# A change to a kernel

A Trainium2 kernel in raw Bass. Each change is traced through the code before it is run; then its result is given, and at the end why.

## The inputs

From the reference program:

~~~python
kernel_name = 'mk_flamingo_gated_d2_seqx_r8_1b9f37'
~~~

The reference program's inputs, by name, type and shape:

~~~text
x: float32 [16, 128, 256]
ctx_1024: float32 [16, 128, 128]
mask_BxS2_bf1: bool [16, 128]
g_xattn: float32 [2]
g_ffn: float32 [2]
L0_xattn_Wq: float32 [256, 2048]
L0_xattn_Wk: float32 [128, 2048]
L0_xattn_Wv: float32 [128, 2048]
L0_xattn_Wo: float32 [2048, 256]
L0_xattn_gq: float32 [128]
L0_xattn_gk: float32 [128]
L0_ffn_gate_W_packed: int32 [2048, 128]
L0_ffn_gate_scales: float32 [2048, 8]
L0_ffn_up_W_packed: int32 [2048, 128]
L0_ffn_up_scales: float32 [2048, 8]
L0_ffn_down_W_packed: int32 [256, 1024]
L0_ffn_down_scales: float32 [256, 64]
L1_xattn_Wq: float32 [256, 2048]
L1_xattn_Wk: float32 [128, 1024]
L1_xattn_Wv: float32 [128, 1024]
L1_xattn_Wo: float32 [2048, 256]
L1_ffn_W_router: float32 [8, 256]
L1_ffn_W_sgate: float32 [1, 256]
L1_ffn_Ws_gate_up: float32 [256, 1408]
L1_ffn_Ws_down: float32 [704, 256]
L1_ffn_We_gate_up: float32 [8, 256, 352]
L1_ffn_We_down: float32 [8, 176, 256]
~~~

## The kernel

This version passes the check below. Parts that the changes do not touch are left out, as marked.

~~~python
from contextlib import ExitStack
import concourse.bass as bass
from concourse import mybir
F32 = mybir.dt.float32
F32R = mybir.dt.float32r
I32 = mybir.dt.int32
U8 = mybir.dt.uint8
ALU = mybir.AluOpType
ACT = mybir.ActivationFunctionType
AX = mybir.AxisListType
P = 128
B = 16
D = 256
KD = D // P
H = 16
GB = 4
G = B // GB
N = GB * P
QH = 4
NQ = H // QH
EPS = 1e-5
MASKED = -float(2 ** 100)
SKV = 8
I_SH, I_MOE, E = 704, 176, 8
NF0 = 2048
NF1 = I_SH + E * I_MOE
def f32(ap):
    return ap.bitcast(F32)
class Core:
    def __init__(self, nc, ctx):
        self.nc, self.ctx = nc, ctx
# ... lines 32 to 36 left out
        self.bank = [ctx.enter_context(nc.psum_tensor(f"bank{i}", [P, N], F32)) for i in range(8)]
        self.sems = []
    def sem(self, name):
        self.sems.append(self.nc.alloc_semaphore(name))
        return self.sems[-1]
# ... lines 42 to 45 left out
    def sb(self, name, shape, dt=F32):
        return self.ctx.enter_context(self.nc.sbuf_tensor(name, shape, dt))
def three_pass(nc, out, w, x, start, stop):
    nc.tensor.matmul(out, w[0], x[0], start=start, stop=False)
    nc.tensor.matmul(out, w[0], x[1], start=False, stop=False)
    return nc.tensor.matmul(out, w[1], x[0], start=False, stop=stop)
def moments(nc, dve, m, bn, mv, sem):
# ... lines 53 to 56 left out
    nc.vector.tensor_tensor(mv[:, 4, :], dev_e, dev_o, ALU.add).then_inc(sem("halves_ready"), 1)
    dve.wait_ge(sem("halves_ready"), m * 2 + 1)
    nc.vector.tensor_scalar(mv[:, 0, :], mv[:, 2, :], 0.5, None, ALU.mult)
    nc.vector.scalar_tensor_tensor(out=mv[:, 5, :], in0=mv[:, 3, :], scalar=0.25, in1=mv[:, 3, :], op0=ALU.mult, op1=ALU.mult)
    nc.vector.tensor_scalar(mv[:, 6, :], mv[:, 4, :], 1.0 / D, EPS, ALU.mult, ALU.add).then_inc(sem("halves_ready"), 1)
# ... lines 62 to 68 stand in the diff
    with ExitStack() as ctx:
        graw = ctx.enter_context(nc.sbuf_tensor("graw", [P, 4], F32))
        loaded = core.sem("gates_loaded")
# ... lines 72 to 74 left out
        with nc.Block() as block:
            @block.sync
            def _(sp):
# ... lines 78 to 82 left out
                sp.wait_ge(x_loaded, 16 * G)
# ... lines 84 to 96 left out
def prepare_attention(nc, core, layer, Wq, Wk, Wv, Wo, w, extra):
# ... lines 98 to 102 left out
    with ExitStack() as ctx:
        def sb(name, shape, dt=F32):
            return ctx.enter_context(nc.sbuf_tensor(f"{name}_p{layer}", shape, dt))
        def sem(name):
            return core.sem(f"{name}_p{layer}")
        q_raw = sb("q_raw", [P, KD, H * P])
        k_raw = sb("k_raw", [P, kv * P])
# ... lines 110 to 113 left out
        filled, hi_done, drained = sem("bank_filled"), sem("hi_done"), sem("bank_drained")
        if layer == 1:
            q_t = sb("q_t", [P, H, KD, P])
            k_t = sb("k_t", [P, kv, P])
# ... lines 118 to 127 stand in the diff
                sp.dma_start(v_raw[:, :], Wv).then_inc(loaded_v, 16)
                sp.dma_start(o_raw[:, :, :], Wo.rearrange("(h d) e -> d h e", d=P)).then_inc(loaded_o, 16)
                sp.dma_start(q_raw[:, :, :], Wq.rearrange("(k c) n -> c k n", c=P)).then_inc(loaded_q, 16)
                sp.dma_start(k_raw[:, :], Wk).then_inc(loaded_k, 16)
                if layer == 1:
                    sp.dma_start(ctx_raw[:, :, :], extra["ctx"].rearrange("b s c -> s b c")).then_inc(loaded_c, 16)
# ... lines 134 to 137 left out
            def _(pe):
                for n, (kind, i) in enumerate(units):
                    out = core.bank[n % 8]
                    if n >= 8:
                        pe.wait_ge(drained, n - 7)
# ... lines 143 to 159 left out
                    elif kind == "vo":
                        if i == 0:
                            pe.wait_ge(loaded_o, 16)
                            pe.wait_ge(drained, n_t)
# ... lines 164 to 166 left out
                    else:
                        for a in range(4):
                            h, k = divmod(4 * i + a, KD)
                            last = nc.tensor.matmul(out[:, a * P:(a + 1) * P], q_t[:, h, k, :], k_t[:, h // rep, :], start=True, stop=True)
                    last.then_inc(filled, 1)
# ... lines 172 to 179 stand in the diff
            @block.scalar
            def _(act):
                if layer == 0:
                    act.wait_ge(loaded_q, 16)
                    for k in range(KD):
                        nc.scalar.activation(w["q"][0][:, k, :], q_raw[:, k, :], ACT.Copy).then_inc(hi_done, 1)
                    act.wait_ge(loaded_k, 16)
                    nc.scalar.activation(w["k"][0][:, :], k_raw[:, :], ACT.Copy).then_inc(hi_done, 1)
                for n, (kind, i) in enumerate(units):
                    act.wait_ge(filled, n + 1)
                    if kind == "v_t":
# ... lines 191 to 196 stand in the diff
                        nc.scalar.activation(target(kind, i, 0), bank_view(n, kind), ACT.Copy).then_inc(hi_done, 1)
            @block.vector
            def _(dve):
                done = 0
                if layer == 0:
# ... lines 202 to 208 left out
                else:
                    nc.vector.memset(f32(w["bias"][:, :]), 0.0).then_inc(zeroed, 1)
                    dve.wait_ge(loaded_m, 32)
                    dve.wait_ge(zeroed, 1)
                    nc.vector.tensor_scalar(w["bias"][0:1, :], maskrow[:, :], 1.0, -MASKED, ALU.subtract, ALU.mult)
                    nc.vector.tensor_copy(w["mask_col"][:, :], maskcol8[:, :])
                    nc.vector.memset(f32(w["bias_row"][:, :]), 0.0).then_inc(zeroed, 1)
                    dve.wait_ge(zeroed, 2)
                    nc.vector.memset(f32(w["bias_row"][0:1, :]), 1.0)
                for n, (kind, i) in enumerate(units):
                    if n < n_t:
                        continue
                    done += 1
                    dve.wait_ge(hi_done, done)
# ... lines 223 to 256 stand in the diff
        def sb(name, shape, dt=F32):
            return ctx.enter_context(nc.sbuf_tensor(f"{name}_a{L}", shape, dt))
        def pair(name, shape):
            return [sb(f"{name}_{p}", shape, F32R) for p in ("hi", "lo")]
        sems = {}
        def sem(name):
# ... lines 263 to 278 stand in the diff
        nmax = sb("nmax", [P, 2, QH])
        nbias = sb("nbias", [P, 2, QH])
# ... lines 281 to 295 stand in the diff
        root = float(P) ** -0.5
        def quads(g, j):
            return g * NQ + j
        def nth(per, m, i):
            return m * per + (i + 1)
        def round_of(name, g, j):
            if name in PROJ:
                return quads(g, j + 1)
            if name in NEXT:
                return g + 1
            if name in ("OUT", "E"):
# ... lines 307 to 326 stand in the diff
            with emit.engine.Fori(0, G - 1) as g:
                for s in orders["body"]:
# ... lines 329 to 336 stand in the diff
                def load(g):
                    src = ctx_dram[bass.ds(g * GB, GB)].rearrange("b s c -> s b c")
                    sp.dma_start(ctx_raw[:, :, :], src).then_inc(sem("ctx_loaded"), 16)
                load(0)
                with sp.Fori(1, G) as g:
                    sp.wait_ge(sem("cn_ready"), g)
                    load(g)
            @block.tensor
            def _(pe):
# ... lines 346 to 360 stand in the diff
                    if name in RING:
                        bank = bank_free(part, g, (name, i, j))
                    if name == "X":
                        if i == 0:
                            pe.wait_ge(sem("xn_ready"), m + 1)
                        for b in range(GB):
                            last = nc.tensor.transpose(bank[:, b * P:(b + 1) * P], xn[:, b, i * P:(i + 1) * P], core.ident[:, :])
                    elif name == "CT":
                        if i == 0:
                            pe.wait_ge(sem("ctx_loaded"), m * 16 + 16)
                        for a in range(2):
# ... lines 372 to 384 stand in the diff
                                              k == 0, k == KD - 1)
                    elif name == "KT":
                        pe.wait_ge(sem("kh_ready"), nth(4, m, i))
# ... lines 388 to 415 stand in the diff
                        pe.wait_ge(sem("probs_scaled"), nth(4, m, i))
                        for h in range(QH):
                            last = nc.tensor.transpose(t_bank[:, h * P:(h + 1) * P], probs[:, i % 2, h, :], core.ident[:, :])
# ... lines 419 to 442 stand in the diff
                            pe.wait_ge(sem("out_read"), 2 * g + 2 + credit("out_read"))
                        for a in range(2):
                            for e in range(KD):
                                last = nc.tensor.transpose(bank[:, (a * KD + e) * P:(a * KD + e + 1) * P],
                                                           out_sb[:, e, (2 * i + a) * P:(2 * i + a + 1) * P], core.ident[:, :])
                    else:
                        return
                    last.then_inc(filled[name], 1)
                step.engine = pe
# ... lines 452 to 479 stand in the diff
                            last = nc.scalar.activation(probs[:, i % 2, h, :], s_bank[i % 2][:, h * P:(h + 1) * P], ACT.Exp,
                                                        bias=nbias[:, i % 2, h:h + 1], scale=scale, accum_out=den[:, i % 2, h:h + 1])
                        last.then_inc(sem("exp_done"), 1)
                    elif name == "T":
                        act.wait_ge(sem("t_filled"), nth(4, m, i))
# ... lines 485 to 493 stand in the diff
                        if L == 0:
                            act.wait_ge(sem("ctx_loaded"), m * 16 + 16)
                            src = ctx_raw
                        else:
# ... lines 498 to 511 stand in the diff
                    if name == "LNA":
                        for b in range(GB):
                            nc.vector.bn_stats(bn[:, b, :], flat(core.x[:, bass.ds(m * GB + b, 1), :])).then_inc(sem("stats_ready"), 1)
                        moments(nc, dve, m, bn, mv, sem)
                    elif name == "LNB":
                        dve.wait_ge(sem("rstd_ready"), m + 1)
                        for b in range(GB):
                            last = nc.vector.tensor_scalar(xn[:, b, :], flat(core.x[:, bass.ds(m * GB + b, 1), :]), mv[:, 0, b:b + 1],
# ... lines 520 to 547 stand in the diff
                        if L == 0 and i == 0:
                            dve.wait_ge(sem("q_norm_ready"), m + 1)
                        dve.wait_ge(sem("max_ready"), nth(4, m, i))
                        if L == 0:
# ... lines 552 to 555 left out
                    elif name == "R":
                        dve.wait_ge(sem("exp_done"), nth(4, m, i))
                        nc.vector.reciprocal(rden[:, i % 2, :], den[:, i % 2, :]).then_inc(sem("rden_ready"), 1)
                    elif name == "T":
                        dve.wait_ge(sem("pt_hi_ready"), nth(4, m, i))
# ... lines 561 to 568 stand in the diff
                            mask = w["mask_col"][:, bass.ds(m * GB, GB)].unsqueeze(2).to_broadcast([P, GB, P])
                            nc.vector.tensor_tensor(cm[:, :, :], ctx_raw[:, :, :], mask, ALU.mult).then_inc(sem("ctx_masked"), 1)
                        dve.wait_ge(sem("cn_hi_ready"), m + 1)
                        src = ctx_raw if L == 0 else cm
                        nc.vector.tensor_tensor(flat(cn[1][:, :, :]), flat(src[:, :, :]), f32(flat(cn[0][:, :, :])),
                                                ALU.subtract).then_inc(sem("cn_ready"), 1)
                    elif name == "E":
# ... lines 576 to 584 stand in the diff
            def _(pool):
                def step(part, g, name, i, j):
                    m = round_of(name, g, j)
                    if name == "LNA":
                        pool.wait_ge(sem("moments_ready"), m + 1)
                        nc.gpsimd.tensor_tensor(rstd[:, :], mv[:, 1, :], core.half[:, 0:GB], ALU.pow).then_inc(sem("rstd_ready"), 1)
                    elif name == "R":
                        pool.wait_ge(sem("rden_ready"), nth(4, m, i))
                        scale = rden[:, i % 2, :].unsqueeze(2).to_broadcast([P, QH, P])
                        nc.gpsimd.tensor_tensor(probs[:, i % 2, :, :], probs[:, i % 2, :, :], scale, ALU.mult).then_inc(sem("probs_scaled"), 1)
                    elif name == "KN":
                        pool.wait_ge(sem("k_ss_ready"), m + 1)
# ... lines 597 to 608 stand in the diff
def flamingo(nc, a, out):
    with ExitStack() as whole:
        core = Core(nc, whole)
        setup_stage(nc, core, a["x"], a["g_xattn"], a["g_ffn"])
        for layer in range(2):
            with ExitStack() as ctx:
                def pair(name, shape):
                    return [ctx.enter_context(nc.sbuf_tensor(f"{name}_{p}{layer}", shape, F32R)) for p in ("hi", "lo")]
                def sb(name, shape, dt=F32):
                    return ctx.enter_context(nc.sbuf_tensor(f"{name}{layer}", shape, dt))
                w = {"q": pair("wq", [P, KD, H * P]), "vo": pair("wvo", [P, H, D])}
                if layer == 0:
                    w["k"] = pair("wk", [P, H * P])
# ... lines 622 to 628 stand in the diff
                prepare_attention(nc, core, layer, a[f"L{layer}_xattn_Wq"], a[f"L{layer}_xattn_Wk"], a[f"L{layer}_xattn_Wv"],
                                  a[f"L{layer}_xattn_Wo"], w, {"ctx": a["ctx_1024"], "mask": a["mask_BxS2_bf1"]})
                attention(nc, core, layer, w, a["ctx_1024"])
            feed_forward(nc, core, layer, a, out)
# ... lines 633 to 648 left out
def dequantise_stage(nc, core, packed, scales, targets):
    CH = 1024
    chunks = [(m, half) for m in range(3) for half in range(2)]
    with ExitStack() as ctx:
        def sb(name, shape, dt=F32):
            return ctx.enter_context(nc.sbuf_tensor(f"{name}_dq", shape, dt))
        def sem(name):
            return core.sem(f"{name}_dq")
        words = [sb(f"words{m}", [P, 2 * CH], I32) for m in range(3)]
        scale = [sb(f"scale{m}", [P, P]) for m in range(3)]
# ... lines 659 to 662 left out
        step_done, ready, filled, hi_done, drained = (sem(n) for n in ("step_done", "ready", "filled", "hi_done", "drained"))
        units = [(c, u) for c in range(len(chunks)) for u in range(4)]
        with nc.Block() as block:
# ... lines 666 to 676 left out
            def _(sp):
                for m in range(3):
                    sp.dma_start(words[m][:, :], packed[m]).then_inc(loaded[m], 16)
                    sp.dma_start(scale[m][:, :], scales[m]).then_inc(loaded[m], 16)
            @block.gpsimd
            def _(pool):
                for c, (m, half) in enumerate(chunks):
# ... lines 684 to 686 left out
                    nc.gpsimd.tensor_tensor(v, v, sc, ALU.mult).then_inc(ready, 1)
            @block.vector
            def _(dve):
# ... lines 690 to 694 left out
                def split(n):
                    c, u = units[n]
                    dve.wait_ge(hi_done, n + 1)
                    nc.vector.tensor_tensor(target(c, u, 1), view(n), f32(target(c, u, 0)), ALU.subtract).then_inc(drained, 1)
                for c, (m, half) in enumerate(chunks):
                    dve.wait_ge(loaded[m], 32)
                    if c >= 2:
                        dve.wait_ge(filled, 4 * (c - 1))
# ... lines 703 to 718 left out
            def _(pe):
                for n, (c, u) in enumerate(units):
                    pe.wait_ge(ready, c + 1)
                    if n >= 8:
                        pe.wait_ge(drained, n - 7)
# ... lines 724 to 726 left out
                    last.then_inc(filled, 1)
            @block.scalar
            def _(act):
                for n, (c, u) in enumerate(units):
                    act.wait_ge(filled, n + 1)
                    nc.scalar.activation(target(c, u, 0), view(n), ACT.Copy).then_inc(hi_done, 1)
def split_stage(nc, core, a, w):
    NT = w["gate"][0].shape[2] // P
    with ExitStack() as ctx:
        def sb(name, shape, dt=F32):
            return ctx.enter_context(nc.sbuf_tensor(f"{name}_sp", shape, dt))
        def sem(name):
            return core.sem(f"{name}_sp")
# ... lines 740 to 744 left out
        zeroed, owned, hi_done, filled, router_zero = sem("zeroed"), sem("owned"), sem("hi_done"), sem("filled"), sem("router_zero")
        full, tail = divmod(I_SH, P)
        with nc.Block() as block:
            @block.sync
            def _(sp):
# ... lines 750 to 761 left out
                sp.dma_start(d_raw[0:rest % P, NT - 1, :], experts[E * I_MOE - rest % P:E * I_MOE]).then_inc(loaded_d, 16)
                sp.wait_ge(router_zero, 1)
                sp.dma_start(router[0:1, :], a["L1_ffn_W_sgate"]).then_inc(loaded_r, 16)
                sp.dma_start(router[1:1 + E, :], a["L1_ffn_W_router"]).then_inc(loaded_r, 16)
# ... lines 766 to 786 left out
            def _(pe):
# ... lines 788 to 790 left out
                last.then_inc(filled, 1)
            @block.scalar
            def _(act):
                act.wait_ge(loaded, 16 * 6)
                for k in range(KD):
                    for s, name in enumerate(("gate", "up")):
                        nc.scalar.activation(w[name][0][:, k, 0:NF1], raw[s][:, k, :], ACT.Copy).then_inc(hi_done, 1)
                act.wait_ge(loaded_d, 16 * 5)
                nc.scalar.activation(flat(w["down"][0][:, :, :]), flat(d_raw[:, :, :]), ACT.Copy).then_inc(hi_done, 1)
# ... lines 800 to 818 left out
def feed_forward(nc, core, layer, a, out_dram):
    L = layer
    NT = (NF0 if L == 0 else NF1 + P - 1) // P
    LAG = 2
    with ExitStack() as ctx:
        def sb(name, shape, dt=F32):
            return ctx.enter_context(nc.sbuf_tensor(f"{name}_f{L}", shape, dt))
        def pair(name, shape):
            return [sb(f"{name}_{p}", shape, F32R) for p in ("hi", "lo")]
        sems = {}
        def sem(name):
            if name not in sems:
                sems[name] = core.sem(f"{name}_f{L}")
            return sems[name]
# ... lines 833 to 850 left out
        xt = pair("xt", [P, KD, B * P])
        xn = sb("xn", [P, GB, D])
# ... lines 853 to 855 left out
        out_sb = sb("out_sb", [P, KD, N])
# ... lines 857 to 867 left out
        out_t, misc, g_bank, u_bank = core.bank[0:2], core.bank[2:4], core.bank[4:6], core.bank[6:8]
        nxt = [("LNA", 0), ("LNB", 0), ("X", 0), ("X", 1)]
        if L == 1:
            nxt += [("RT", 0), ("RTT", 0), ("FT", 0)]
        at = {3: nxt[:1], 5: nxt[1:2], 6: nxt[2:4], 8: nxt[4:5], 9: nxt[5:6], 12: nxt[6:7]}
        def group_order(last):
            order = []
            for i in range(NT):
                order += [("GU", i)] + ([("F", i)] if L == 1 else []) + [("A", i)] + ([("D", i - LAG)] if i >= LAG else [])
                if not last:
                    order += at.get(i, [])
            return order + [("FLUSH", 0)] + [("D", i) for i in range(NT - LAG, NT)] + [("OUT", 0), ("E", 0), ("E", 1)]
        orders = {"start": nxt, "body": group_order(False), "last": group_order(True)}
        per = {"X": 2, "RT": 1, "RTT": 1, "FT": 1, "F": NT, "E": 2}
        NEXT_STEPS = ("LNA", "LNB", "X", "RT", "RTT", "FT")
        filled = {n: sem(f"{n.lower()}_filled") for n in per if L == 1 or n in ("X", "E")}
        released = {n: sem(f"{n.lower()}_released") for n in filled}
        rings = {}
        for part, order in orders.items():
            ring = [s for s in order if s[0] in per]
            shift = len(ring) % 2 if part == "start" else 0
            rings[part] = ring, {s: (n + shift) % 2 for n, s in enumerate(ring)}
        assert len(rings["body"][0]) % 2 == 0
        def nth(n, m, i):
            return m * n + (i + 1)
        def round_of(name, g):
            return g + 1 if name in NEXT_STEPS else g
# ... lines 895 to 902 left out
        with nc.Block() as block:
# ... lines 904 to 912 left out
            def _(pe):
                def bank_free(part, g, step):
                    ring, slots = rings[part]
# ... lines 916 to 926 left out
                def step(part, g, name, i):
# ... lines 928 to 951 left out
                        pe.wait_ge(sem("h_ready"), g * NT + i + 1 + credit("h_ready"))
                        if i == 0:
                            pe.wait_ge(sem("out_read"), 2 * g + credit("out_read"))
# ... lines 955 to 961 left out
                            pe.wait_ge(sem("out_read"), 2 * g + 2 + credit("out_read"))
# ... lines 963 to 985 left out
            def _(act):
# ... lines 987 to 989 left out
                def step(part, g, name, i):
# ... lines 991 to 994 left out
                        nc.scalar.activation(xt[0][:, i, bass.ds(m * N, N)], bank[:, :], ACT.Copy).then_inc(sem("x_hi_ready"), 1)
# ... lines 996 to 1005 left out
                            nc.scalar.activation(out_sb[:, e, :], out_t[e][:, :], ACT.Copy).then_inc(sem("out_read"), 1)
# ... lines 1007 to 1017 left out
                act.sem_inc(sem("out_read"), 1)
# ... lines 1019 to 1058 left out
                    nc.vector.tensor_tensor(hs[1][:, s, :], hid[:, i % 2, :], f32(hs[0][:, s, :]), ALU.subtract).then_inc(sem("h_ready"), 1)
# ... lines 1060 to 1073 left out
                        dve.wait_ge(sem("x_hi_ready"), nth(2, m, i))
# ... lines 1075 to 1077 left out
                        dve.wait_ge(sem("h_ready"), g * NT + max(i - 1, 0) + credit("h_ready"))
# ... lines 1079 to 1097 left out
                dve.sem_inc(released["E"], 1)
                dve.sem_inc(sem("h_ready"), 1)
# ... lines 1100 to 1131 left out
~~~

## The check

Each version is built for the chip and then run in the instruction-level simulator with its race detector on. The run must end, and the outputs must be finite and agree with the reference within bounds. A version can fail by a data race, a semaphore race, a deadlock, NaN or inf, wrong values, a read of memory that it has not written, or a refusal by the build. The simulator fills memory that was never written with NaN and refuses most reads of bytes that still belong to an earlier tile. The race detector takes semaphore waits and drains, with what follows from them, as order. Queue order serves between TensorE's matmuls and transposes, except in the row-tile case below; on another engine it does not order a compute instruction's write after an earlier compute instruction's read, whatever the distance. It also counts as data races, when nothing orders them, two engines on one PSUM bank and 32-partition quadrant, reads included; two matmuls from different row tiles of one tiling mode into one bank and quadrant; and two Pool instructions in which different Q7 cores both read or both write the same 16 partitions, the cores being counted from each operand's start partition. A wait on an engine's compute instruction covers its earlier compute instructions. Most reads of SBUF or PSUM bytes last written under another tensor's name are refused, padding included.

## Change 1, to the kernel above

~~~diff
--- before.py
+++ after.py
@@ -62,7 +62,7 @@
     dve.wait_ge(sem("halves_ready"), m * 2 + 2)
     nc.vector.tensor_tensor(mv[:, 1, :], mv[:, 6, :], mv[:, 5, :], ALU.add).then_inc(sem("moments_ready"), 1)
 def credit(name):
-    return 1 if name in ("E", "K", "pc_ready", "out_read", "h_ready") else 0
+    return {"k_summed": 2, "E": 1, "pc_ready": 1, "out_read": 1, "h_ready": 1}.get(name, 0)
 def flat(ap):
     return ap.rearrange("p a b -> p (a b)")
 def setup_stage(nc, core, x, g_xattn, g_ffn):
@@ -118,10 +118,10 @@
             ctx_raw, maskrow, maskcol8 = sb("ctx_raw", [P, B, P]), sb("maskrow", [1, B * P], U8), sb("maskcol8", [P, B], U8)
             loaded_c, loaded_m, zeroed = sem("loaded_c"), sem("loaded_m"), sem("zeroed")
         units = [("v_t", i) for i in range(nv_t)] + [("q_t", i) for i in range(nq_t)] + [("k_t", i) for i in range(nk_t)]
+        if layer == 1:
+            units += [("ctx", i) for i in range(G)]
         n_t = len(units)
-        units += [("vo", i) for i in range(H // 2)]
-        if layer == 1:
-            units += [("ctx", i) for i in range(G)] + [("m", i) for i in range(KD * H // 4)]
+        units += [("vo", i) for i in range(H // 2)] + ([("m", i) for i in range(KD * H // 4)] if layer else [])
         with nc.Block() as block:
             @block.sync
             def _(sp):
@@ -172,8 +172,6 @@
             def target(kind, i, part):
                 if kind == "vo":
                     return flat(w["vo"][part][:, 2 * i:2 * i + 2, :])
-                if kind == "ctx":
-                    return w["ctx_t"][part][:, i * N:(i + 1) * N]
                 return w["q"][part].rearrange("p k (h c) -> p h k c", c=P)[:, 2 * i:2 * i + 2, :, :]
             def bank_view(n, kind):
                 return core.bank[n % 8][:, :].rearrange("p (h k c) -> p h k c", h=2, k=KD) if kind == "m" else core.bank[n % 8][:, :]
@@ -191,6 +189,8 @@
                         nc.scalar.activation(flat(v_t[:, 4 * i:4 * i + 4, :]), core.bank[n % 8][:, :], ACT.Copy).then_inc(drained, 1)
                     elif kind == "q_t":
                         nc.scalar.activation(q_t[:, 2 * i:2 * i + 2, :, :].rearrange("p h k c -> p (h k c)"), core.bank[n % 8][:, :], ACT.Copy).then_inc(drained, 1)
+                    elif kind == "ctx":
+                        nc.scalar.activation(w["ctx_t"][:, i * N:(i + 1) * N], core.bank[n % 8][:, :], ACT.Copy).then_inc(drained, 1)
                     elif kind == "k_t":
                         nc.scalar.activation(flat(k_t[:, 4 * i:4 * i + 4, :]), core.bank[n % 8][:, :], ACT.Copy).then_inc(drained, 1)
                     else:
@@ -223,34 +223,40 @@
                     nc.vector.tensor_tensor(target(kind, i, 1), bank_view(n, kind), f32(target(kind, i, 0)),
                                             ALU.subtract).then_inc(drained, 1)
 def quad_order(layer, j):
-    nxt = [("X", 0), ("X", 1)] + ([("CT", 0), ("CT", 1)] if layer == 0 else [])
-    first = [("S", 0), ("S", 1)] + ([("W", j - 1)] if j else []) + ([("LNB", 0)] + nxt if j == NQ - 1 else [])
-    lna = [("LNA", 0)] if j == NQ - 2 else []
+    lna = [("LNA", 0)] if j == 2 else []
+    lnb = [("LNB", 0)] if j == 2 else []
+    ct = [("CT", 0), ("CT", 1)] if j == 2 and layer == 0 else []
+    x = [("X", 0), ("X", 1)] if j == 3 else []
+    out = [("OUT", 0)] if j == NQ else []
+    e0, e1 = ([("E", 0)], [("E", 1)]) if j == NQ else ([], [])
+    cn = [("CN", 0)] if j == NQ - 1 else []
     if layer == 0:
-        return first + [("K", 0), ("R", 0), ("K", 1), ("T", 0), ("K", 2), ("R", 1), ("K", 3), ("KN", 0), ("S", 2), ("C", 0),
-                        ("Q", 0), ("T", 1), ("KH", 0), ("Q", 1), ("R", 2), ("S", 3), ("KH", 1), ("KT", 0), ("C", 1), ("T", 2),
-                        ("KH", 2), ("Q", 2), ("KT", 1), ("KH", 3), ("C", 2), ("R", 3), ("Q", 3), ("T", 3), ("KT", 2)] + lna + [
-                        ("KT", 3), ("SSQ", 0), ("C", 3)]
-    return first + [("R", 0), ("Q", 0), ("T", 0), ("R", 1), ("S", 2), ("C", 0), ("Q", 1), ("T", 1), ("R", 2), ("S", 3),
-                    ("C", 1), ("Q", 2), ("T", 2), ("R", 3), ("C", 2), ("Q", 3), ("T", 3)] + lna + [("C", 3)]
-def start_order(layer):
-    if layer == 0:
-        return ([("LNA", 0), ("LNB", 0), ("X", 0), ("X", 1), ("CT", 0), ("CT", 1)] + [("K", b) for b in range(4)] + [("KN", 0)]
-                + [("KH", b) for b in range(4)] + [("Q", b) for b in range(4)] + [("KT", b) for b in range(4)] + [("SSQ", 0), ("CN", 0)])
-    return [("LNA", 0), ("LNB", 0), ("X", 0), ("X", 1)] + [("Q", b) for b in range(4)] + [("CN", 0)]
+        return ([("EX", 0), ("S", 1), ("K", 0), ("R", 0), ("W", 0), ("EX", 1), ("K", 1), ("T", 0), ("W", 1), ("R", 1), ("K", 2), ("C", 0)]
+                + x + lna + [("S", 2), ("K", 3), ("T", 1), ("EX", 2), ("W", 2), ("KN", 0), ("Q", 0), ("C", 1), ("R", 2), ("W", 3)] + out
+                + [("KH", 0), ("S", 3), ("Q", 1), ("T", 2), ("EX", 3), ("KH", 1)] + e0 + [("Q", 2), ("KH", 2), ("C", 2), ("R", 3)] + e1
+                + [("Q", 3), ("KT", 0), ("KH", 3), ("SSQ", 0)] + lnb + [("KT", 1), ("T", 3), ("KT", 2), ("KT", 3), ("S", 4), ("C", 3)] + cn + ct)
+    return ([("EX", 0), ("S", 1), ("W", 0), ("R", 0)] + x + [("Q", 0), ("EX", 1), ("T", 0), ("W", 1), ("R", 1), ("C", 0)] + lna
+            + [("Q", 1), ("S", 2), ("W", 2), ("T", 1), ("EX", 2), ("W", 3)] + out + [("R", 2), ("C", 1), ("S", 3)] + e0
+            + [("T", 2)] + e1 + [("Q", 2), ("EX", 3), ("R", 3), ("Q", 3), ("C", 2)] + lnb + [("T", 3), ("S", 4), ("C", 3)] + cn)
 NEXT = ("LNA", "LNB", "X", "CT", "CN")
 PROJ = ("K", "KN", "KH", "Q", "KT", "SSQ")
 RING = ("X", "CT", "K", "Q", "KT", "SSQ", "E")
-def group_order(layer, last):
-    out = []
-    for j in range(NQ):
-        for name, i in quad_order(layer, j):
-            if last and (name in NEXT or (name in PROJ and j == NQ - 1)):
-                continue
-            out.append((name, i, j))
+def orders_of(layer):
+    def quad(j):
+        return [(name, i, j) for name, i in quad_order(layer, j)]
     j = NQ - 1
-    out += [("W", j, j), ("OUT", 0, j)] + ([] if last else [("CN", 0, j)]) + [("E", 0, j), ("E", 1, j)]
-    return out
+    if layer == 0:
+        first = ([("LNA", 0), ("LNB", 0), ("CT", 0), ("CT", 1)] + [("K", b) for b in range(GB)] + [("X", 0), ("X", 1), ("KN", 0)]
+                 + [("KH", b) for b in range(GB)] + [("Q", b) for b in range(GB)] + [("SSQ", 0)] + [("KT", b) for b in range(GB)])
+    else:
+        first = [("LNA", 0), ("LNB", 0), ("X", 0), ("X", 1)] + [("Q", b) for b in range(QH)]
+    start = [(name, i, j) for name, i in first + [("S", 4), ("CN", 0)]]
+    start += [s for s in quad(NQ) if s[0] not in ("W", "OUT", "E")]
+    body = quad(1) + quad(2) + quad(3) + quad(4)
+    last = [s for s in quad(1) + quad(2) if s[0] not in NEXT]
+    last += [s for s in quad(3) if s[0] not in NEXT + PROJ and s[:2] != ("S", 4)]
+    last += [("W", h, NQ) for h in range(QH)] + [("OUT", 0, NQ), ("E", 0, NQ), ("E", 1, NQ)]
+    return {"start": start, "body": body, "last": last}
 def attention(nc, core, layer, w, ctx_dram):
     L = layer
     with ExitStack() as ctx:
@@ -263,16 +269,14 @@
             if name not in sems:
                 sems[name] = core.sem(f"{name}_a{L}")
             return sems[name]
-        q = pair("q", [P, 2, QH, N])
+        q = sb("q", [P, 2, QH, N])
         probs = sb("probs", [P, 2, QH, P])
         pt = pair("pt", [P, QH * P])
-        pc = pair("pc", [P, GB, QH, P])
+        pc = pair("pc", [P, 2, GB, QH, P])
         xt = pair("xt", [P, KD, N])
         cn = pair("cn", [P, GB, P])
         ctx_raw = sb("ctx_raw", [P, GB, P])
-        q_sq = sb("q_sq", [P, QH, N])
-        xn = q_sq[:, 2:4, :].rearrange("p a (t d) -> p (a t) d", d=D)
-        out_sb = q_sq[:, 0:2, :]
+        out_sb = sb("out_sb", [P, KD, N])
         bn = sb("bn", [P, GB, 6])
         mv = sb("mv", [P, 7, GB])
         rstd = sb("rstd", [P, GB])
@@ -281,15 +285,18 @@
         den = sb("den", [P, 2, QH])
         rden = sb("rden", [P, 2, QH])
         if L == 0:
+            q_sq = sb("q_sq", [P, QH, N])
+            xn = q_sq[:, 2:4, :].rearrange("p a (t d) -> p (a t) d", d=D)
             k_raw = sb("k_raw", [P, GB, QH * P])
-            k_sq = sb("k_sq", [P, QH * P])
-            kt = pair("kt", [P, GB, QH * P])
+            k_sq = sb("k_sq", [P, 2, QH * P])
+            kt = sb("kt", [P, GB, QH * P])
             ct = pair("ct", [P, GB, P])
             k_ss = sb("k_ss", [P, GB * QH])
             k_r = sb("k_r", [P, GB * QH])
             q_ss = sb("q_ss", [P, GB * QH])
             q_r = sb("q_r", [P, 2, GB * QH])
         else:
+            xn = sb("xn", [P, GB, D])
             cm = sb("cm", [P, GB, P])
         out_t = core.bank[0:2]
         proj_bank, s_bank, t_bank, c_bank = core.bank[2:4], core.bank[4:6], core.bank[6], core.bank[7]
@@ -307,20 +314,16 @@
                 return g
             return quads(g, j)
         per = {"X": 2, "CT": 2, "K": 4, "Q": 4, "KT": 4, "SSQ": 1, "E": 2}
-        released = {n: sem(f"{n.lower()}_released") for n in per}
         filled = {n: sem(f"{n.lower()}_filled") for n in per}
-        hi_ready = {n: sem(f"{n.lower()}_hi_ready") for n in ("X", "CT", "Q", "KT")}
-        body = [s for s in group_order(L, False) if s[0] in RING]
-        assert len(body) % 2 == 0
-        def bank_slots(order, start):
-            slots, n = {}, 0
+        released = {"X": sem("x_split"), "CT": sem("ct_split"), "K": sem("k_copied"), "Q": sem("q_copied"), "KT": sem("kt_copied"),
+                    "SSQ": sem("ssq_copied"), "E": sem("x_updated")}
+        orders = orders_of(L)
+        rings = {}
+        for part, order in orders.items():
             ring = [s for s in order if s[0] in RING]
-            shift = len(ring) % 2 if start else 0
-            for n, s in enumerate(ring):
-                slots[s] = (n + shift) % 2
-            return ring, slots
-        orders = {"start": [(n, i, NQ - 1) for n, i in start_order(L)], "body": group_order(L, False), "last": group_order(L, True)}
-        rings = {k: bank_slots(o, k == "start") for k, o in orders.items()}
+            shift = len(ring) % 2 if part == "start" else 0
+            rings[part] = ring, {s: (n + shift) % 2 for n, s in enumerate(ring)}
+        assert len(rings["body"][0]) % 2 == 0 and rings["start"][0][-2:] == rings["body"][0][-2:]
         def walk(emit):
             for s in orders["start"]:
                 emit("start", -1, *s)
@@ -329,8 +332,6 @@
                     emit("body", g, *s)
             for s in orders["last"]:
                 emit("last", G - 1, *s)
-        def scores_done(g, j, b):
-            return nth(4, quads(g, j), b)
         with nc.Block() as block:
             @block.sync
             def _(sp):
@@ -346,15 +347,11 @@
                 def bank_free(part, g, step):
                     ring, slots = rings[part]
                     at = ring.index(step)
-                    if at >= 2:
-                        n, i, j = ring[at - 2]
-                        pe.wait_ge(released[n], nth(per[n], round_of(n, g, j), i) + credit(n))
-                    elif part != "start":
-                        pe.wait_ge(released["E"], g * 2 + credit("E"))
-                        if L == 0:
-                            pe.wait_ge(released["SSQ"], nth(1, quads(g, 0), 0))
-                        else:
-                            pe.wait_ge(released["Q"], nth(4, quads(g, 0), 3))
+                    if at < 2 and part == "start":
+                        return proj_bank[slots[step]]
+                    before, gb = (ring, g) if at >= 2 else (rings["body"][0], g - 1)
+                    n, i, j = before[at - 2]
+                    pe.wait_ge(released[n], nth(per[n], round_of(n, gb, j), i))
                     return proj_bank[slots[step]]
                 def step(part, g, name, i, j):
                     m = round_of(name, g, j)
@@ -372,13 +369,13 @@
                             last = nc.tensor.transpose(bank[:, a * P:(a + 1) * P], ctx_raw[:, 2 * i + a, :], core.ident[:, :])
                     elif name == "K":
                         if i % 2 == 0:
-                            pe.wait_ge(released["CT"], nth(2, g + (1 if j == NQ - 1 else 0), i // 2))
+                            pe.wait_ge(sem("ct_split"), nth(2, g + (j + 1) // NQ, i // 2))
                         t = (j + 1) % NQ
                         cols = slice(t * QH * P, (t + 1) * QH * P)
                         last = three_pass(nc, bank[:, :], [c[:, i, :] for c in ct], [k[:, cols] for k in w["k"]], True, True)
                     elif name == "Q":
                         if i == 0:
-                            pe.wait_ge(released["X"], nth(2, g + (1 if j == NQ - 1 else 0), 1))
+                            pe.wait_ge(sem("x_split"), nth(2, g + (j + 1) // NQ, 1))
                         h = (j + 1) % NQ * QH + i
                         for k in range(KD):
                             last = three_pass(nc, bank[:, :], [a[:, k, h * P:(h + 1) * P] for a in w["q"]], [a[:, k, :] for a in xt],
@@ -388,28 +385,26 @@
                         for h in range(QH):
                             last = nc.tensor.transpose(bank[:, h * P:(h + 1) * P], k_raw[:, i, h * P:(h + 1) * P], core.ident[:, :])
                     elif name == "SSQ":
+                        pe.wait_ge(sem("q_squared"), nth(4, m, QH - 1))
                         for b in range(GB):
                             for h in range(QH):
                                 last = nc.tensor.matmul(bank[:, b * QH + h:b * QH + h + 1], q_sq[:, h, b * P:(b + 1) * P], core.ones[:, :],
                                                         start=True, stop=True)
                     elif name == "S":
+                        j, i = j + i // GB, i % GB
                         if i == 0:
+                            pe.wait_ge(sem("q_copied"), nth(4, quads(g, j), 3))
                             if L == 0:
-                                pe.wait_ge(released["SSQ"], m + 1)
-                            else:
-                                pe.wait_ge(released["Q"], nth(4, m, 3))
+                                pe.wait_ge(sem("kt_copied"), nth(4, quads(g, j), 3))
                         bank = s_bank[i % 2]
                         if L == 1:
-                            keys = [a[:, bass.ds((g * GB + i) * P, P)] for a in w["ctx_t"]]
-                            bias = w["bias"][:, bass.ds((g * GB + i) * P, P)]
+                            batch = (g + j // NQ) * GB + i
+                            bias = w["bias"][:, bass.ds(batch * P, P)].unsqueeze(1).to_broadcast([P, QH, P])
+                            nc.tensor.matmul(bank[:, :], w["bias_row"][:, :], bias, start=True, stop=False)
+                            keys = w["ctx_t"][:, bass.ds(batch * P, P)]
                         for h in range(QH):
-                            out = bank[:, h * P:(h + 1) * P]
-                            queries = [a[:, j % 2, h, i * P:(i + 1) * P] for a in q]
-                            if L == 0:
-                                last = three_pass(nc, out, queries, [a[:, i, h * P:(h + 1) * P] for a in kt], True, True)
-                            else:
-                                nc.tensor.matmul(out, w["bias_row"][:, :], bias, start=True, stop=False)
-                                last = three_pass(nc, out, queries, keys, False, True)
+                            last = nc.tensor.matmul(bank[:, h * P:(h + 1) * P], q[:, j % 2, h, i * P:(i + 1) * P],
+                                                    kt[:, i, h * P:(h + 1) * P] if L == 0 else keys, start=L == 0, stop=L == 0 or h == QH - 1)
                         last.then_inc(sem("s_filled"), 1)
                         return
                     elif name == "T":
@@ -419,24 +414,23 @@
                         last.then_inc(sem("t_filled"), 1)
                         return
                     elif name == "C":
-                        if i == 0 and j == 0:
-                            pe.wait_ge(sem("cn_ready"), g + 1)
+                        if i == 0 and j == NQ:
+                            pe.wait_ge(sem("cn_ready"), g + 2)
                         pe.wait_ge(sem("pt_ready"), nth(4, m, i))
                         pe.wait_ge(sem("pc_ready"), m * 4 + i + credit("pc_ready"))
                         last = three_pass(nc, c_bank[:, :], [a[:, i, :] for a in cn], [a[:, :] for a in pt], True, True)
                         last.then_inc(sem("c_filled"), 1)
                         return
                     elif name == "W":
-                        pe.wait_ge(sem("pc_ready"), nth(4, quads(g, i), GB - 1) + credit("pc_ready"))
                         if i == 0:
+                            pe.wait_ge(sem("pc_ready"), nth(4, m - 1, GB - 1) + credit("pc_ready"))
+                        if i == 0 and j == 1:
                             pe.wait_ge(sem("out_read"), 2 * g + credit("out_read"))
-                        for h in range(QH):
-                            hh = i * QH + h
-                            for e in range(KD):
-                                last = three_pass(nc, out_t[e][:, :], [a[:, hh, e * P:(e + 1) * P] for a in w["vo"]],
-                                                  [a[:, :, h, :] for a in pc], hh == 0, hh == H - 1)
-                        if i == NQ - 1:
-                            last.then_inc(sem("out_filled"), 1)
+                        hh = (j - 1) * QH + i
+                        for e in range(KD):
+                            last = three_pass(nc, out_t[e][:, :], [a[:, hh, e * P:(e + 1) * P] for a in w["vo"]],
+                                              [a[:, (j - 1) % 2, :, i, :] for a in pc], hh == 0, hh == H - 1)
+                        last.then_inc(sem("w_done"), 1)
                         return
                     elif name == "E":
                         if i == 0:
@@ -452,28 +446,27 @@
                 walk(step)
             @block.scalar
             def _(act):
-                def hi(name, m, i, out, in_, scale=1.0):
-                    act.wait_ge(filled[name], nth(per[name], m, i))
-                    nc.scalar.activation(out, in_, ACT.Copy, scale=scale).then_inc(hi_ready[name], 1)
                 def step(part, g, name, i, j):
                     m = round_of(name, g, j)
                     bank = proj_bank[rings[part][1][(name, i, j)]] if name in RING else None
+                    if name in ("X", "CT", "KT") or name == "Q" and L == 1:
+                        act.wait_ge(filled[name], nth(per[name], m, i))
                     if name == "X":
-                        hi(name, m, i, xt[0][:, i, :], bank[:, :])
+                        nc.scalar.activation(xt[0][:, i, :], bank[:, :], ACT.Copy).then_inc(sem("x_hi_ready"), 1)
                     elif name == "CT":
-                        hi(name, m, i, flat(ct[0][:, 2 * i:2 * i + 2, :]), bank[:, 0:2 * P])
+                        nc.scalar.activation(flat(ct[0][:, 2 * i:2 * i + 2, :]), bank[:, 0:2 * P], ACT.Copy).then_inc(sem("ct_hi_ready"), 1)
                     elif name == "KT":
-                        hi(name, m, i, kt[0][:, i, :], bank[:, :], w["gain"][:, 0:1])
+                        nc.scalar.activation(kt[:, i, :], bank[:, :], ACT.Copy, scale=w["gain"][:, 0:1]).then_inc(sem("kt_copied"), 1)
+                    elif name == "Q" and L == 0:
+                        act.wait_ge(sem("q_copied"), nth(4, m, i))
+                        nc.scalar.activation(q_sq[:, i, :], q[:, (j + 1) % 2, i, :], ACT.Square).then_inc(sem("q_squared"), 1)
                     elif name == "Q":
-                        act.wait_ge(filled[name], nth(4, m, i))
-                        if L == 0:
-                            nc.scalar.activation(q_sq[:, i, :], bank[:, :], ACT.Square)
-                        hi(name, m, i, q[0][:, (j + 1) % 2, i, :], bank[:, :])
+                        nc.scalar.activation(q[:, (j + 1) % 2, i, :], bank[:, :], ACT.Copy).then_inc(sem("q_copied"), 1)
                     elif name == "K":
-                        act.wait_ge(filled[name], nth(4, m, i))
-                        act.wait_ge(released["K"], m * 4 + i + credit("K"))
-                        nc.scalar.activation(k_sq[:, :], bank[:, :], ACT.Square).then_inc(sem("k_squared"), 1)
-                    elif name == "S":
+                        act.wait_ge(sem("k_summed"), nth(4, m, i) - 2 + credit("k_summed"))
+                        act.wait_ge(sem("k_copied"), nth(4, m, i))
+                        nc.scalar.activation(k_sq[:, i % 2, :], k_raw[:, i, :], ACT.Square).then_inc(sem("k_squared"), 1)
+                    elif name == "EX":
                         act.wait_ge(sem("bias_ready"), nth(4, m, i))
                         for h in range(QH):
                             scale = q_r[:, j % 2, i * QH + h:i * QH + h + 1] if L == 0 else root
@@ -485,9 +478,9 @@
                         nc.scalar.activation(pt[0][:, :], t_bank[:, :], ACT.Copy).then_inc(sem("pt_hi_ready"), 1)
                     elif name == "C":
                         act.wait_ge(sem("c_filled"), nth(4, m, i))
-                        nc.scalar.activation(flat(pc[0][:, i, :, :]), c_bank[:, :], ACT.Copy).then_inc(sem("pc_hi_ready"), 1)
+                        nc.scalar.activation(flat(pc[0][:, j % 2, i, :, :]), c_bank[:, :], ACT.Copy).then_inc(sem("pc_hi_ready"), 1)
                     elif name == "OUT":
-                        act.wait_ge(sem("out_filled"), g + 1)
+                        act.wait_ge(sem("w_done"), g * H + H)
                         for e in range(KD):
                             nc.scalar.activation(out_sb[:, e, :], out_t[e][:, :], ACT.Copy).then_inc(sem("out_read"), 1)
                     elif name == "CN":
@@ -498,14 +491,11 @@
                             act.wait_ge(sem("ctx_masked"), m + 1)
                             src = cm
                         nc.scalar.activation(flat(cn[0][:, :, :]), flat(src[:, :, :]), ACT.Copy).then_inc(sem("cn_hi_ready"), 1)
-                act.sem_inc(sem("out_read"), 1)
+                act.sem_inc(sem("out_read"), credit("out_read"))
                 step.engine = act
                 walk(step)
             @block.vector
             def _(dve):
-                def lo(name, m, i, out, in_, hi_part):
-                    dve.wait_ge(hi_ready[name], nth(per[name], m, i))
-                    nc.vector.tensor_tensor(out, in_, f32(hi_part), ALU.subtract).then_inc(released[name], 1)
                 def step(part, g, name, i, j):
                     m = round_of(name, g, j)
                     bank = proj_bank[rings[part][1][(name, i, j)]] if name in RING else None
@@ -520,28 +510,29 @@
                                                            rstd[:, b:b + 1], ALU.subtract, ALU.mult)
                         last.then_inc(sem("xn_ready"), 1)
                     elif name == "X":
-                        lo(name, m, i, xt[1][:, i, :], bank[:, :], xt[0][:, i, :])
+                        dve.wait_ge(sem("x_hi_ready"), nth(2, m, i))
+                        nc.vector.tensor_tensor(xt[1][:, i, :], bank[:, :], f32(xt[0][:, i, :]), ALU.subtract).then_inc(sem("x_split"), 1)
                     elif name == "CT":
-                        lo(name, m, i, flat(ct[1][:, 2 * i:2 * i + 2, :]), bank[:, 0:2 * P], flat(ct[0][:, 2 * i:2 * i + 2, :]))
-                    elif name == "Q":
-                        lo(name, m, i, q[1][:, (j + 1) % 2, i, :], bank[:, :], q[0][:, (j + 1) % 2, i, :])
-                    elif name == "KT":
-                        dve.wait_ge(hi_ready[name], nth(4, m, i))
-                        nc.vector.scalar_tensor_tensor(out=kt[1][:, i, :], in0=bank[:, :], scalar=w["gain"][:, 0:1],
-                                                       in1=f32(kt[0][:, i, :]), op0=ALU.mult, op1=ALU.subtract).then_inc(released[name], 1)
+                        dve.wait_ge(sem("ct_hi_ready"), nth(2, m, i))
+                        hi, lo = (flat(c[:, 2 * i:2 * i + 2, :]) for c in ct)
+                        nc.vector.tensor_tensor(lo, bank[:, 0:2 * P], f32(hi), ALU.subtract).then_inc(sem("ct_split"), 1)
+                    elif name == "Q" and L == 0:
+                        dve.wait_ge(filled[name], nth(4, m, i))
+                        nc.vector.tensor_copy(q[:, (j + 1) % 2, i, :], bank[:, :]).then_inc(sem("q_copied"), 1)
                     elif name == "K":
+                        dve.wait_ge(filled[name], nth(4, m, i))
+                        nc.vector.tensor_copy(k_raw[:, i, :], bank[:, :]).then_inc(sem("k_copied"), 1)
                         dve.wait_ge(sem("k_squared"), nth(4, m, i))
-                        last = nc.vector.tensor_reduce(k_ss[:, i * QH:(i + 1) * QH], k_sq[:, :].rearrange("p (h d) -> p h d", d=P), AX.X, ALU.add)
-                        if i == GB - 1:
-                            last.then_inc(sem("k_summed"), 1)
-                        nc.vector.tensor_copy(k_raw[:, i, :], bank[:, :]).then_inc(released[name], 1)
+                        nc.vector.tensor_reduce(k_ss[:, i * QH:(i + 1) * QH], k_sq[:, i % 2, :].rearrange("p (h d) -> p h d", d=P), AX.X,
+                                                ALU.add).then_inc(sem("k_summed"), 1)
                     elif name == "KN":
-                        dve.wait_ge(sem("k_summed"), m + 1)
+                        dve.wait_ge(sem("k_summed"), nth(4, m, GB - 1) + credit("k_summed"))
                         nc.vector.tensor_scalar(k_ss[:, :], k_ss[:, :], P * EPS, None, ALU.add).then_inc(sem("k_ss_ready"), 1)
                     elif name == "SSQ":
                         dve.wait_ge(filled[name], m + 1)
-                        nc.vector.tensor_scalar(q_ss[:, :], bank[:, 0:GB * QH], P * EPS, None, ALU.add).then_inc(released[name], 1)
+                        nc.vector.tensor_scalar(q_ss[:, :], bank[:, 0:GB * QH], P * EPS, None, ALU.add).then_inc(sem("ssq_copied"), 1)
                     elif name == "S":
+                        m, j, i = m + i // GB, j + i // GB, i % GB
                         dve.wait_ge(sem("s_filled"), nth(4, m, i))
                         nc.vector.tensor_reduce(nmax[:, i % 2, :], s_bank[i % 2][:, :].rearrange("p (h s) -> p h s", s=P), AX.X, ALU.max,
                                                 negate=True).then_inc(sem("max_ready"), 1)
@@ -561,8 +552,8 @@
                         nc.vector.tensor_tensor(pt[1][:, :], t_bank[:, :], f32(pt[0][:, :]), ALU.subtract).then_inc(sem("pt_ready"), 1)
                     elif name == "C":
                         dve.wait_ge(sem("pc_hi_ready"), nth(4, m, i))
-                        nc.vector.tensor_tensor(flat(pc[1][:, i, :, :]), c_bank[:, :], f32(flat(pc[0][:, i, :, :])),
-                                                ALU.subtract).then_inc(sem("pc_ready"), 1)
+                        hi, lo = (flat(c[:, j % 2, i, :, :]) for c in pc)
+                        nc.vector.tensor_tensor(lo, c_bank[:, :], f32(hi), ALU.subtract).then_inc(sem("pc_ready"), 1)
                     elif name == "CN":
                         if L == 1:
                             dve.wait_ge(sem("ctx_loaded"), m * 16 + 16)
@@ -576,9 +567,9 @@
                         dve.wait_ge(filled[name], nth(2, m, i))
                         here = flat(core.x[:, bass.ds(g * GB + 2 * i, 2), :])
                         nc.vector.scalar_tensor_tensor(out=here, in0=bank[:, :], scalar=core.gates[:, L:L + 1], in1=here,
-                                                       op0=ALU.mult, op1=ALU.add).then_inc(released[name], 1)
-                for first in [released["E"], sem("pc_ready")] + ([released["K"]] if L == 0 else []):
-                    dve.sem_inc(first, 1)
+                                                       op0=ALU.mult, op1=ALU.add).then_inc(sem("x_updated"), 1)
+                for first in ["pc_ready"] + (["k_summed"] if L == 0 else []):
+                    dve.sem_inc(sem(first), credit(first))
                 step.engine = dve
                 walk(step)
             @block.gpsimd
@@ -597,12 +588,12 @@
                         nc.gpsimd.tensor_tensor(k_r[:, :], k_ss[:, :], core.half[:, :], ALU.pow).then_inc(sem("k_r_ready"), 1)
                         pool.wait_ge(sem("k_r_ready"), m + 1)
                     elif name == "KH":
-                        pool.wait_ge(released["K"], nth(4, m, i) + credit("K"))
+                        pool.wait_ge(sem("k_copied"), nth(4, m, i))
                         keys = k_raw[:, i, :].rearrange("p (h d) -> p h d", d=P)
                         scale = k_r[:, i * QH:(i + 1) * QH].unsqueeze(2).to_broadcast([P, QH, P])
                         nc.gpsimd.tensor_tensor(keys, keys, scale, ALU.mult).then_inc(sem("kh_ready"), 1)
                     elif name == "SSQ":
-                        pool.wait_ge(released["SSQ"], m + 1)
+                        pool.wait_ge(sem("ssq_copied"), m + 1)
                         nc.gpsimd.tensor_tensor(q_r[:, (j + 1) % 2, :], q_ss[:, :], core.half[:, :], ALU.pow).then_inc(sem("q_norm_ready"), 1)
                 step.engine = pool
                 walk(step)
@@ -622,7 +613,7 @@
                     w["gain"] = sb("gain", [P, 1])
                     gain_stage(nc, core, w["gain"], a["L0_xattn_gq"], a["L0_xattn_gk"])
                 else:
-                    w["ctx_t"] = pair("ctx_t", [P, B * P])
+                    w["ctx_t"] = sb("ctx_t", [P, B * P])
                     w["bias"] = sb("bias", [P, B * P], F32R)
                     w["bias_row"] = sb("bias_row", [P, P], F32R)
                     w["mask_col"] = sb("mask_col", [P, B])
~~~

### Trace

1. Hunks in order.
 - `credit`: now a table, `k_summed` 2, no `K`.
 - `prepare_attention`: `ctx` units move before `n_t`; `ctx_t` becomes one F32 tensor drained by ScalarE alone.
 - `quad_order`, `orders_of`: new software pipeline, with `EX` split from `S`, `S` 4 for the next round, and `W` per head.
 - Buffers: `q` and `kt` single F32, `pc` double, `k_sq` double, `out_sb` and L1 `xn` own tensors.
 - `released` maps onto named semaphores; `bank_free` uses the body ring with `g - 1`.
 - The PE, ScalarE, VectorE and Pool steps are rewritten to match; `w_done` replaces `out_filled`.

2. Preparation. Is `drained` still unambiguous? ScalarE increments it for every unit below `n_t`, now including `ctx`. VectorE increments only after `hi_done`, which comes from `vo`/`m`, and PE's first `vo` waits `drained, n_t`. So no VectorE increment can stand in for a missing ScalarE one. VectorE skips `n < n_t`, and in that loop `done` counts only split units. The PE lines for `ctx` are left out.

3. Round numbers. Start has `g=-1`, `j=3`: projections give quads(-1,4)=0, and `S` 4 becomes j=4, i=0, round 0. Start's quad 4 is round 0. Body g=0 runs rounds 1,2,3,4; g=2 runs 9..12. Last, g=3, runs 13,14,15, with projections only in quads 1 and 2 (rounds 14, 15) and no `S` 4 in quad 3. All 16 rounds occur once.

4. Ring. L0 body: 4·13 + X2 + CT2 + E2 = 58, even. L0 start is 17+13=30, shift 0. L1 body is 20, start 10. The last two are KT2, KT3 at j=4 (L0) and Q2, Q3 at j=4 (L1), the same in start, so the assertion holds. Body g=0, at=0 in L1: `round_of("Q",-1,4)` = 1, wait q_copied ≥ 4+3 = 7, which start's Q2 of round 1 provides. Last uses gb=2, the final body trip. `x_updated` needs no credit because no lookup precedes the first E.

5. K path. `k_summed` starts at 2; Square number c waits c+1, so c=2 needs one reduction, that of c=0, the previous reader of `k_sq[0]`. KN waits 4m+4+2, all four. Does Pool's KH overwrite `k_raw` while Square reads? Pool reaches KH after `k_ss_ready`, which follows all `k_squared` waits. VectorE's next copy into `k_raw` waits filled K, behind the KT transposes on PE.

6. Q path L0. VectorE copies the bank, then ScalarE squares from `q`. SSQ now waits `q_squared` 4m+4. `q[(j+1)%2]` was last read by `S` 3 of quad j-1, earlier in PE order than Q. The next overwrite, two quads later, comes after SSQ, hence after the square's read.

7. Alias `xn` = `q_sq[:, 2:4]`. LNB at quad 2 stands after SSQ, and VectorE's SSQ step waits filled SSQ, so PE has finished reading. X reads it at quad 3 before Q2; Square 2 waits `q_copied`, behind filled Q2, behind X. The alias is safe.

8. Single `kt`. Quad j's KT overwrites keys that S1..S3 of quad j read. S3 precedes KT0 in the order, and ScalarE waits filled KT. `S` 4 waits `kt_copied` 4m'+4 of the new round, m' = quads(g, j+1).

9. `s_bank` reuse has no direct wait. S2 needs EX0 finished: T0 precedes S2 in both layers and waits `probs_scaled`, which follows `rden_ready` and `exp_done`. T1 precedes S3, T2 precedes S4, and T3 precedes S4 and the next S1. The same chain protects `probs`, `den` and `nbias`: EX0' depends on S4, and so on T2.

10. `t_bank`, `c_bank`: both layers interleave T0,C0,T1,C1,T2,C2,T3,C3. C waits `pt_ready`, so the next T follows the split; C also waits `pc_ready` ≥ 4m+i+1.

11. `pc`. C writes `pc[j%2]`, W reads `pc[(j-1)%2]` after `pc_ready` ≥ 4(m-1)+5. At j=1 it reads half 0, written by quad 4. An overwrite by quad j+1 waits `c_filled`, behind W of quad j. In last, W at j=4 has m=16 and reads half 1, round 15.

12. Output. Each group has 16 W steps, so `w_done` g·16+16 is exact. hh runs 0..15 with start at 0 only. W at j=1 waits `out_read` ≥ 2g+1, E waits ≥ 2g+3, and the initial value is 1. `out_sb` is rewritten only after `w_done` of the next group, behind E on PE.

13. Next-group data. CN at quad 3 follows C3, whose `c_filled` ScalarE has awaited, so `cn` is free. C at j=4 waits g+2, and CN of m=g+1 provides g+2. The load of g+1 waits `cn_ready` g+1, after CT and CN of g; CT in body g then waits 16(g+2). Start supplies cn_ready 1. K picks group g+(j+1)//4: j=2 gives g, j=3 gives g+1. CT comes after quad 2's last K. X precedes quad 3's Q.

14. `q_r`. SSQ at j writes half (j+1)%2; VectorE's S 4 uses the shifted j and waits `q_norm_ready` of that round. Old readers on ScalarE, the EX steps of quad j-1, precede Square 3 there, hence PE's SSQ and Pool's write.

15. L1 scores. The bias matmul with start covers all 512 columns; the four F32 matmuls have start=False. The Trainium skill's PSUM page says a matmul without `first_mm` adds where the bit is set, and the bias matmul has set every column. The last flag has no effect on hardware. Each matmul has both operands of one dtype, and `bias` broadcasts to [P,4,P]. Batch index: start (-1+1)·4, body g=2 j=4 gives 12+i, last gives 12+i.

16. Is there a cycle? Every wait names an earlier step or an earlier engine of the same step: KT3 after KH3, SSQ after Q3, EX3 after S3, OUT after W3, E after OUT. In K the order is VectorE copy, ScalarE square, VectorE reduce.

17. Space. L0: q −16, pc +16, out_sb +4, k_sq +2, kt −8 KiB, net −2. L1 shrinks by 8 KiB. Semaphore counts stay about level. `credit("E")` remains for the feed-forward stage.

18. Weighing: no unordered access, unmet count or wrong index was found. The riskiest access is `S` 4 and the next S1 overwriting score banks with no wait of their own; `pe.wait_ge(sem("probs_scaled"), nth(4, m, i))` in the T before each closes it. Some risk remains in the mixed accumulation group and in `g - 1` within register expressions. The forecast is a pass.

Verdict before the run: it passes the check (chance of passing: 82 in 100).

### Result

The version passed the check.

## Why change 1 passed

A near version failed with a data race:

~~~text
PsumBankConflict: PSUM bank conflict (core 0): Activation READ(bank2) and the earlier DVE READ(bank2) both use PSUM bank 2, partitions 0-31, and nothing orders them: the earlier instruction is DVE instruction #30 and engine Activation is only synchronized with DVE instructions through #28.
Prior Instruction I-2520 : DVE TensorCopy wait:S[k_filled_a0]>=1 out=[dt.float32@k_raw_a0_set:[[2048, 128], [1, 512]]] in=[dt.float32@bank2_set:[[512, 128], [1, 512]]]  update:S[k_copied_a0]++1
[cut]
~~~

From that version to this one:

~~~diff
--- before.py
+++ after.py
@@ -316,7 +316,6 @@
         per = {"X": 2, "CT": 2, "K": 4, "Q": 4, "KT": 4, "SSQ": 1, "E": 2}
         filled = {n: sem(f"{n.lower()}_filled") for n in per}
-        released = {"X": [sem("x_split")], "CT": [sem("ct_split")], "K": [sem("k_copied"), sem("k_squared")],
-                    "Q": [sem("q_copied")] + ([sem("q_squared")] if L == 0 else []), "KT": [sem("kt_copied")],
-                    "SSQ": [sem("ssq_copied")], "E": [sem("x_updated")]}
+        released = {"X": sem("x_split"), "CT": sem("ct_split"), "K": sem("k_copied"), "Q": sem("q_copied"), "KT": sem("kt_copied"),
+                    "SSQ": sem("ssq_copied"), "E": sem("x_updated")}
         orders = orders_of(L)
         rings = {}
@@ -353,6 +352,5 @@
                     before, gb = (ring, g) if at >= 2 else (rings["body"][0], g - 1)
                     n, i, j = before[at - 2]
-                    for s in released[n]:
-                        pe.wait_ge(s, nth(per[n], round_of(n, gb, j), i))
+                    pe.wait_ge(released[n], nth(per[n], round_of(n, gb, j), i))
                     return proj_bank[slots[step]]
                 def step(part, g, name, i, j):
@@ -452,5 +450,5 @@
                     m = round_of(name, g, j)
                     bank = proj_bank[rings[part][1][(name, i, j)]] if name in RING else None
-                    if bank is not None and name not in ("SSQ", "E"):
+                    if name in ("X", "CT", "KT") or name == "Q" and L == 1:
                         act.wait_ge(filled[name], nth(per[name], m, i))
                     if name == "X":
@@ -461,10 +459,12 @@
                         nc.scalar.activation(kt[:, i, :], bank[:, :], ACT.Copy, scale=w["gain"][:, 0:1]).then_inc(sem("kt_copied"), 1)
                     elif name == "Q" and L == 0:
-                        nc.scalar.activation(q_sq[:, i, :], bank[:, :], ACT.Square).then_inc(sem("q_squared"), 1)
+                        act.wait_ge(sem("q_copied"), nth(4, m, i))
+                        nc.scalar.activation(q_sq[:, i, :], q[:, (j + 1) % 2, i, :], ACT.Square).then_inc(sem("q_squared"), 1)
                     elif name == "Q":
                         nc.scalar.activation(q[:, (j + 1) % 2, i, :], bank[:, :], ACT.Copy).then_inc(sem("q_copied"), 1)
                     elif name == "K":
                         act.wait_ge(sem("k_summed"), nth(4, m, i) - 2 + credit("k_summed"))
-                        nc.scalar.activation(k_sq[:, i % 2, :], bank[:, :], ACT.Square).then_inc(sem("k_squared"), 1)
+                        act.wait_ge(sem("k_copied"), nth(4, m, i))
+                        nc.scalar.activation(k_sq[:, i % 2, :], k_raw[:, i, :], ACT.Square).then_inc(sem("k_squared"), 1)
                     elif name == "EX":
                         act.wait_ge(sem("bias_ready"), nth(4, m, i))
~~~

The easiest place to break was a projection bank with two readers. In the near version, ScalarE's K step waited on `filled["K"]` and ran `nc.scalar.activation(k_sq[:, i % 2, :], bank[:, :], ACT.Square)`. VectorE waited on the same semaphore and copied the same bank into `k_raw`. The message shows that pair: the DVE TensorCopy waits `k_filled_a0>=1` and reads bank2, and Activation is synchronized with DVE only through #28, not #30. The Activation instruction is not printed in full; it is likely the first K square.

The deciding rule is in the message and the stated check: two engines on one bank and quadrant need an order, reads included. The Trainium skill's PSUM page agrees that ScalarE-read with VectorE-read collides on trn2.

Here ScalarE runs `act.wait_ge(sem("k_copied"), nth(4, m, i))` and squares `k_raw[:, i, :]` in SBUF, so VectorE alone reads the K bank. Layer 0's Q had the same shape in the near version (that pair is not run) and now squares `q` after `q_copied`. Since the copy is the only bank read, `pe.wait_ge(released[n], ...)` on `k_copied` or `q_copied` suffices for reuse. X and CT still have two readers, ordered by `x_hi_ready` and `ct_hi_ready`.

The trace in hindsight. The forecast was right. Step 6 (for Q) and step 16 (for K) carry the order: VectorE copies, then ScalarE squares. None says outright that this leaves one engine on the bank, and step 18 names the score banks as the riskiest place instead, so the real risk is only partly closed.

Step 2 is false in "hi_done, which comes from `vo`/`m`": in layer 0 ScalarE also increments `hi_done` for KD = 2 copies into `w["q"][0]` and one into `w["k"][0]`, three in all. Its "`done` counts only split units" is said of the loop over `units`; the lines before that loop for layer 0 are left out.

Step 17's "Semaphore counts stay about level" is an estimate. The pass settles, for the simulator, step 18's doubts on the mixed accumulation group and `g - 1`.

To carry over. When a PSUM bank's copy and its square are placed on different engines, check that both do not read the bank behind the same filled wait; here the square reads the SBUF copy after the copy's semaphore.
